# Longer lags between the dense and edge pipelines of both layers, with helper, semaphore and formatting clean-up

A Trainium2 kernel in raw Bass, reviewed for correctness before it was run.

## The reference

~~~python
import numpy as np
import jax
import jax.numpy as jnp
def _softmax(x, axis=-1):
    return jax.nn.softmax(x, axis=axis)
def _gelu(x):
    return jax.nn.gelu(x, approximate=True)
def _silu(x):
    return jax.nn.silu(x)
def _sigmoid(x):
    return jax.nn.sigmoid(x)
def _layernorm(x, axis=-1, eps=1e-05):
    m = jnp.mean(x, axis=axis, keepdims=True)
    v = jnp.var(x, axis=axis, keepdims=True)
    return (x - m) / jnp.sqrt(v + eps)
def _scatter_add(tgt, idx, src, axis=0):
    return tgt.at[idx].add(src)
def _segment_sum(src, seg, n):
    return jax.ops.segment_sum(src, seg, n)
kernel_name = 'mk_gnn_preln_d2_gnn_r32_9a7814'
def setup_inputs(seed: int=0):
    np.random.seed(seed)
    _w = jnp.asarray
    def _rec_inputs():
        import jax
        import jax.numpy as jnp
        _gk = jax.random.key(seed)
        x = -0.000202 + 1 * jax.random.normal(jax.random.fold_in(_gk, 1), (50000, 128), jnp.float32)
        src = jax.random.randint(jax.random.fold_in(_gk, 2), (25000,), 0, 50000, jnp.int32)
        dst = jax.random.randint(jax.random.fold_in(_gk, 3), (25000,), 0, 50000, jnp.int32)
        _o = jnp.argsort(dst, stable=True)
        src = src[_o]
        dst = dst[_o]
        edge_attr_128 = -5.16925e-05 + 1.00005 * jax.random.normal(jax.random.fold_in(_gk, 13), (25000, 128), jnp.float32)
        return (x, src, dst, edge_attr_128)
    x, src, dst, edge_attr_128 = _rec_inputs()
    def _L0_gnn_setup():
        import jax, jax.numpy as jnp
        import numpy as np
        N_NODES = 50000
        N_EDGES = 25000
        D = 128
        key = jax.random.key(seed)
        k1, k2, k3, k4 = jax.random.split(key, 4)
        feat = jax.random.normal(k1, (N_NODES, D), dtype=jnp.float32)
        W = jax.random.normal(k2, (D, D), dtype=jnp.float32) * (1.0 / np.sqrt(D))
        b = jnp.zeros((D,), dtype=jnp.float32)
        eps = jnp.zeros((1,), dtype=jnp.float32)
        src = jax.random.randint(k3, (N_EDGES,), 0, N_NODES, dtype=jnp.int64 if jax.config.jax_enable_x64 else jnp.int32)
        dst = jax.random.randint(k4, (N_EDGES,), 0, N_NODES, dtype=jnp.int64 if jax.config.jax_enable_x64 else jnp.int32)
        return {'feat': feat, 'W': W, 'b': b, 'eps': eps, 'src': src, 'dst': dst}
    _L0_gnn_all = _L0_gnn_setup()
    _L0_gnn_in = {k: v for k, v in _L0_gnn_all.items() if k in ('W', 'b', 'eps')}
    del _L0_gnn_all
    def _L1_gnn_setup():
        import jax, jax.numpy as jnp
        import numpy as np
        N, E, B = (50000, 25000, 16)
        DX = DE = DU = DO = 128
        IN1 = 2 * DX + DE + DU
        IN2 = DX + DO + DU
        key = jax.random.key(seed)
        ks = jax.random.split(key, 9)
        x = jax.random.normal(ks[0], (N, DX), dtype=jnp.float32)
        edge_index = jax.random.randint(ks[1], (2, E), 0, N, dtype=jnp.int64)
        edge_attr = jax.random.normal(ks[2], (E, DE), dtype=jnp.float32)
        u = jax.random.normal(ks[3], (B, DU), dtype=jnp.float32)
        batch = jnp.sort(jax.random.randint(ks[4], (N,), 0, B, dtype=jnp.int64))
        W1 = jax.random.normal(ks[5], (DO, IN1), dtype=jnp.float32) / np.sqrt(IN1)
        b1 = jnp.zeros((DO,), dtype=jnp.float32)
        W2 = jax.random.normal(ks[6], (DO, IN2), dtype=jnp.float32) / np.sqrt(IN2)
        b2 = jnp.zeros((DO,), dtype=jnp.float32)
        return {'x': x, 'edge_index': edge_index, 'edge_attr': edge_attr, 'u': u, 'batch': batch, 'W1': W1, 'b1': b1, 'W2': W2, 'b2': b2}
    _L1_gnn_all = _L1_gnn_setup()
    _L1_gnn_in = {k: v for k, v in _L1_gnn_all.items() if k in ('u', 'W1', 'b1', 'W2', 'b2')}
    del _L1_gnn_all
    return {'x': x, 'src': src, 'dst': dst, 'edge_attr_128': edge_attr_128, 'L0_gnn_W': _L0_gnn_in['W'], 'L0_gnn_b': _L0_gnn_in['b'], 'L0_gnn_eps': _L0_gnn_in['eps'], 'L1_gnn_u': _L1_gnn_in['u'], 'L1_gnn_W1': _L1_gnn_in['W1'], 'L1_gnn_b1': _L1_gnn_in['b1'], 'L1_gnn_W2': _L1_gnn_in['W2'], 'L1_gnn_b2': _L1_gnn_in['b2']}
def reference(x, src, dst, edge_attr_128, L0_gnn_W, L0_gnn_b, L0_gnn_eps, L1_gnn_u, L1_gnn_W1, L1_gnn_b1, L1_gnn_W2, L1_gnn_b2):
    import jax
    import jax.numpy as jnp
    def _L0_gnn_ref(feat, W, b, eps, src, dst):
        import jax, jax.numpy as jnp
        import numpy as np
        N_NODES = 50000
        N_EDGES = 25000
        D = 128
        msgs = feat[src]
        neigh = jax.ops.segment_sum(msgs, dst, num_segments=N_NODES)
        rst = (1.0 + eps) * feat + neigh
        out = jnp.einsum('nd,de->ne', rst, W) + b
        return out
    def _L1_gnn_ref(x, edge_index, edge_attr, u, batch, W1, b1, W2, b2):
        import jax, jax.numpy as jnp
        import numpy as np
        N, E, B = (50000, 25000, 16)
        DX = DE = DU = DO = 128
        IN1 = 2 * DX + DE + DU
        IN2 = DX + DO + DU
        col, row = (edge_index[0], edge_index[1])
        msg_in = jnp.concatenate([x[row], x[col], edge_attr, u[batch[row]]], axis=1)
        edge_messages = jax.nn.relu(msg_in @ W1.T + b1)
        aggregated = jax.ops.segment_sum(edge_messages, row, num_segments=x.shape[0])
        node_in = jnp.concatenate([x, aggregated, u[batch]], axis=1)
        return jax.nn.relu(node_in @ W2.T + b2)
    edge_index = jnp.stack([src, dst])
    batch0 = jnp.zeros((50000,), jnp.int32)
    h = jnp.maximum(_layernorm(x, axis=-1), 0.0)
    x = x + _L0_gnn_ref(h, L0_gnn_W, L0_gnn_b, L0_gnn_eps, src, dst)
    h = jnp.maximum(_layernorm(x, axis=-1), 0.0)
    x = x + _L1_gnn_ref(h, edge_index, edge_attr_128, L1_gnn_u, batch0, L1_gnn_W1, L1_gnn_b1, L1_gnn_W2, L1_gnn_b2)
    return x
_drawn_inputs = setup_inputs
def setup_inputs(seed=0):
    import zlib
    import numpy as np
    out = dict(_drawn_inputs(seed))
    spreads = {'L0_gnn_b': (0.0, 0.1), 'L1_gnn_b1': (0.0, 0.592), 'L1_gnn_b2': (0.0, 0.1)}
    factors = {}
    for name, (base, spread) in spreads.items():
        noise = np.random.default_rng([zlib.crc32(name.encode()), seed]).standard_normal(out[name].shape)
        drawn = base * np.exp(spread * noise) if base else spread * noise
        out[name] = jnp.asarray(drawn.astype(out[name].dtype))
    for name, factor in factors.items():
        out[name] = (out[name] * factor).astype(out[name].dtype)
    return out
~~~

## The kernel before

This version passed the check below.

Parts that the change does not touch are left out, as marked.

~~~python
from contextlib import ExitStack
import concourse.bass as bass
from concourse import mybir
ALU = mybir.AluOpType
ACT = mybir.ActivationFunctionType
AX = mybir.AxisListType
F32 = mybir.dt.float32
I32 = mybir.dt.int32
P = 128
ROWS = 4
BATCH = P * ROWS
PAIR = 2 * P
UNROLL = 4
BAND_BELOW = 2
BAND_ABOVE = 2
LN_EPS = 1e-5
WARM_UP = 20
class Plan:
    def __init__(self, count, dense0=None, edge0=None):
        self.count, self.dense0, self.edge0 = count, dense0, edge0
        ends = [b + count for b in (dense0, edge0) if b is not None]
        self.steps = max(ends)
    def has_dense(self, s):
        return self.dense0 is not None and self.dense0 <= s < self.dense0 + self.count
    def has_edge(self, s):
        return self.edge0 is not None and self.edge0 <= s < self.edge0 + self.count
    def pattern(self, tick, reach):
        near = []
        for s in range(tick - reach, tick + reach + 1):
# ... lines 30 to 33 left out
class Step:
# ... lines 35 to 58 left out
    def last_pair(self):
        return self.known == self.plan.edge0 + self.plan.count - 1
def count_before(step, start, per=1):
    return (step.number - start) * per
def uses_of_slot(step, start):
    first = start + (step.known - start) % UNROLL
    return (step.number - first) // UNROLL + 1 if isinstance(step.turn, int) else \
# ... lines 66 to 84 left out
def gnn_kernel(nc, x, src, dst, edge_attr, W0, b0, eps, u, W1, b1, W2, b2, out):
    N, D = x.shape
    E = src.shape[0]
# ... lines 88 to 98 left out
    DUMPS = 4
    assert n_pair % 2 == 0
    x1_dram = nc.dram_tensor("x1_scratch", (N + DUMPS * P, D), F32, kind="Internal").ap()
    agg_dram = nc.dram_tensor("agg_scratch", (N + DUMPS * P, D), F32, kind="Internal").ap()
    last_dst = nc.dram_tensor("last_dst", (PAIR,), I32, kind="Internal").ap()
    with ExitStack() as ctx:
        def sb(name, shape, dt=F32):
            return ctx.enter_context(nc.sbuf_tensor(name, shape, dt))
        def sem(name):
            return ctx.enter_context(nc.semaphore(name))
# ... lines 109 to 124 left out
        X = sb("X", [P, UNROLL, 8, P])
        H = sb("H", [P, 2, 8, P])
# ... lines 127 to 148 left out
        bank = [ctx.enter_context(nc.psum_tensor(f"bank{i}", [P, 4, P], F32)) for i in range(8)]
# ... lines 150 to 174 left out
        with ExitStack() as setup:
            def ssem(name):
                return ctx.enter_context(nc.semaphore(name))
# ... lines 178 to 199 left out
            def _(sp):
                sp.wait_ge(pads_ready, 2)
                for t, of in enumerate((src, dst)):
                    sp.dma_start(pair_i[t][0:n_pair - 1],
                                 of[0:(n_pair - 1) * PAIR].rearrange("(q h e) -> q h e", h=2, e=P))\
                      .then_inc(pairs_in, 16)
                    sp.dma_start(pair_i[t][n_pair - 1:n_pair].rearrange("q h e -> q (h e)")[:, 0:tail_edges],
                                 of[(n_pair - 1) * PAIR:E].rearrange("(a e) -> a e", a=1)).then_inc(pairs_in, 16)
                sp.dma_start(w2_in[:, 0:3, :], W2.rearrange("o (c k) -> o c k", c=3)).then_inc(weights_in, 16)
                sp.dma_start(w1_in[:, :, :], W1.rearrange("o (c k) -> o c k", c=4)).then_inc(weights_in, 16)
                sp.dma_start(w0_edge[:, :], W0).then_inc(weights_in, 16)
                with nc.allow_non_contiguous_dma(reason="one vector, a number to a partition"):
                    sp.dma_start(u_col[:, :], u[0:1, :].rearrange("a d -> d a")).then_inc(weights_in, 16)
                sp.dma_start(eps_col[:, :], eps.rearrange("(a d) -> a d", a=1).partition_broadcast(P)).then_inc(weights_in, 16)
                sp.dma_start(brow[:, 0, :], b1.rearrange("(a d) -> a d", a=1)).then_inc(rows_in, 16)
                sp.dma_start(brow[:, 1, :], b2.rearrange("(a d) -> a d", a=1)).then_inc(rows_in, 16)
                sp.wait_ge(dve_consts, 6)
                for table in (x1_dram, agg_dram):
                    sp.dma_start(table[N:N + DUMPS * P, :].rearrange("(p h) d -> p h d", h=DUMPS), zeros)\
                      .then_inc(dump_zeroed, 16)
                for r in range(ROWS):
                    sp.dma_start(b0_row[:, r, :], b0.rearrange("(a d) -> a d", a=1)).then_inc(b0_in, 16)
                sp.wait_ge(pairs_in, 64)
                sp.dma_start(last_dst.rearrange("(a e) -> a e", a=1),
                             pair_i[1][n_pair - 1:n_pair].rearrange("q h e -> q (h e)")).then_inc(last_kept, 16)
                sp.wait_ge(dump_zeroed, 32)
                sp.wait_ge(b0_in, 16 * ROWS)
                sp.wait_ge(last_kept, 16)
            @block.gpsimd
            def _(pool):
                nc.gpsimd.memset(pair_i[0][last_quarter:n_pair, 1, tail_edges - P:], 0).then_inc(pads_ready, 1)
                nc.gpsimd.iota(pair_i[1][last_quarter:n_pair, 1, tail_edges - P:], pattern=[[1, pad_edges]],
                               base=N + DUMPS * P - pad_edges, channel_multiplier=0).then_inc(pads_ready, 1)
                pool.wait_ge(pads_ready, 2)
                pool.wait_ge(dve_consts, 2)
                nc.gpsimd.affine_select(out=ident[:, :], in_=ident[:, :], compare_op=ALU.not_equal, fill=1.0,
                                        base=0, pattern=[[-1, P]], channel_multiplier=1).then_inc(pool_consts, 1)
                nc.gpsimd.affine_select(out=later[:, :], in_=later[:, :], compare_op=ALU.is_gt, fill=0.0,
                                        base=0, pattern=[[1, PAIR]], channel_multiplier=-1).then_inc(pool_consts, 1)
                nc.gpsimd.iota(dump_i[:, :], pattern=[[P, DUMPS]], base=N, channel_multiplier=1).then_inc(pool_consts, 1)
                nc.gpsimd.iota(base_i[:, :], pattern=[[0, 1]], base=0, channel_multiplier=BATCH).then_inc(pool_consts, 1)
                nc.gpsimd.iota(least_i[:, 0::2], pattern=[[32, n_pair // 2]], base=-32,
                               channel_multiplier=0).then_inc(pool_consts, 1)
                nc.gpsimd.iota(least_i[:, 1::2], pattern=[[32, n_pair // 2]], base=0,
                               channel_multiplier=0).then_inc(pool_consts, 1)
            @block.tensor
            def _(pe):
                pe.wait_ge(pool_consts, 1)
                pe.wait_ge(pairs_f, 2)
                for t in range(2):
                    for h in range(2):
                        last = nc.tensor.transpose(bank[2][:, 2 * t + h, 0:n_pair], pair_f[t][:, h, :],
                                                   ident[0:n_pair, 0:n_pair])
# ... lines 253 to 259 left out
                nc.tensor.matmul(bank[5][0:1, 0, 0:1], ok[0:n_pair, :], ones_col[0:n_pair, :],
                                 start=True, stop=True).then_inc(counted, 1)
                pe.wait_ge(weights_in, 80)
                for c in range(3):
                    nc.tensor.transpose(bank[1][:, c, :], w2_in[:, c, :], ident[:, :])
# ... lines 265 to 267 left out
            @block.scalar
            def _(act):
                act.wait_ge(dve_consts, 5)
                nc.scalar.activation(sd[:, 0, 0:1], eps_ln[:, :], ACT.Sqrt)
            @block.vector
            def _(dve):
# ... lines 274 to 291 left out
                last.then_inc(dst_ready, 1)
                dve.wait_ge(pool_consts, 6)
                nc.vector.tensor_copy(base_f[:, :], base_i[:, :]).then_inc(band_link, 1)
                nc.vector.tensor_copy(dump_f[:, :], dump_i[:, :]).then_inc(table_link, 1)
                nc.vector.tensor_copy(least_f, least_i).then_inc(table_link, 1)
                dve.wait_ge(bounded, 2)
                dve.wait_ge(band_link, 1)
                nc.vector.tensor_scalar(bound[0:n_pair, 2:3], bound[0:n_pair, 0:1], base_f[0:n_pair, :],
                                        float((BAND_ABOVE + 1) * BATCH), ALU.subtract, ALU.is_lt).then_inc(band_link, 1)
                nc.vector.tensor_scalar(bound[0:n_pair, 3:4], bound[0:n_pair, 1:2], base_f[0:n_pair, :],
                                        float(-BAND_BELOW * BATCH), ALU.subtract, ALU.is_ge).then_inc(band_link, 1)
                dve.wait_ge(bounds_turned, 1)
                nc.vector.tensor_copy(extreme, bank[4][0:1, 1:3, 0:n_pair]).then_inc(table_link, 1)
# ... lines 305 to 318 left out
                nc.vector.tensor_scalar(fast[:, :], bank[5][0:1, 0, 0:1], float(n_pair) - 0.5, None, ALU.is_ge)
                dve.wait_ge(weights_in, 80)
                nc.vector.tensor_scalar(eps_col[:, :], eps_col[:, :], 1.0, None, ALU.add).then_inc(one_eps, 1)
                nc.vector.tensor_scalar(u_wide, zeros[:, 0, :], u_col[:, :], None, ALU.add).then_inc(u_ready, 1)
                dve.wait_ge(one_eps, 1)
                nc.vector.tensor_scalar(w0_node[:, :], w0_edge[:, :], eps_col[:, :], None, ALU.mult)
        def constant_terms(pe):
# ... lines 326 to 331 left out
            for _ in range(WARM_UP):
                nc.tensor.transpose(bank[7][:, 0, :], ident[:, :], ident[:, :])
        def keep_constant_terms(act):
            nc.scalar.copy(w2T[:, :, :], bank[1][:, 0:3, :])
            nc.scalar.copy(w1T[:, :, :], bank[0][:, :, :]).then_inc(w_ready, 1)
            act.wait_ge(biased, 1)
            for r in range(ROWS):
                last = nc.scalar.copy(c2_fill[:, r, :], bank[3][:, 1, :])
            last.then_inc(c2_ready, 1)
            for r in range(2):
                nc.scalar.copy(c1_row[:, r, :], bank[3][0:1, 0, :])
        def node_rows(table, step):
            if step.last_batch:
                rows = table[N - tail_nodes:N, :].rearrange("(p r) d -> p r d", r=tail_rows)
                return rows, tail_parts, tail_rows
            rows = table[bass.ds(step.batch * BATCH, BATCH), :].rearrange("(p r) d -> p r d", r=ROWS)
            return rows, P, ROWS
        def normalised(step, second):
            lo = 0 if step.dense else 4
            hi = (8 if second else 6) if step.edge else 4
            return lo, hi
        semaphores = {}
        def layer_phase(name, second, fast_plan, slow_plan, fill=False):
            with ExitStack() as scope:
                def psem(what, of=None):
                    key = f"{of or layer}_{what}"
                    if key not in semaphores:
                        semaphores[key] = ctx.enter_context(nc.semaphore(key))
                    return semaphores[key]
                layer = "second" if second else "first"
                x_in = [psem(f"x_in{i}") for i in range(UNROLL)]
                edge_in = [psem(f"edge_in{i}") for i in range(UNROLL)]
                side_in = [psem(f"side_in{i}") for i in range(UNROLL)]
                agg_loaded = [psem(f"agg_loaded{i}") for i in range(2)]
                stored = [psem(f"stored{i}") for i in range(2)]
                filled = psem("filled")
                scattered = [psem(f"scattered{i}") for i in range(2)]
                staged = psem("staged")
                placed = psem("placed")
                same_ready = psem("same_ready")
                same_kept = psem("same_kept")
                stat_link = psem("stat_link", name)
                mv_ready = psem("mv_ready", name)
                sd_ready = psem("sd_ready", name)
                rstd_link = psem("rstd_link", name)
                coef_ready = psem("coef_ready", name)
                h_ready = psem("h_ready", name)
                flipped = psem("flipped")
                hT_ready = psem("hT_ready")
                edge_flipped = psem("edge_flipped")
                eT_ready = psem("eT_ready")
                msg_made = psem("msg_made")
                msg_ready = psem("msg_ready")
                summed = psem("summed")
                sumT_ready = psem("sumT_ready")
# ... lines 387 to 396 left out
                scatter_to = agg_dram if second else x1_dram
                def wait_scattered(eng, step, e0):
                    eng.wait_ge(scattered[(step.known - e0) % 2], uses_in_two(step, e0) * 32)
                def wait_all_scattered(eng):
                    for parity in range(2):
# ... lines 402 to 414 left out
                def _(sp):
                    def program(plan):
                        d0, e0 = plan.dense0, plan.edge0
                        def tick(now):
                            if now.dense and second:
                                if now.at(-2).dense:
                                    sp.wait_ge(z_link, count_before(now.at(-1), d0))
                                if e0 is not None:
                                    last_pair = now.at(BAND_ABOVE - d0 + e0)
# ... lines 424 to 430 left out
                                sp.dma_start(agg_in[0:parts, now.slot % 2, 0:r, :], rows)\
                                  .then_inc(agg_loaded[now.slot % 2], 16)
                            ahead = now.at(3)
                            if ahead.dense:
                                if now.at(-1).dense:
                                    sp.wait_ge(node_out_ready, count_before(now, d0))
                                rows, parts, r = node_rows(x1_dram if second else x, ahead)
                                sp.dma_start(X[0:parts, ahead.slot, 0:r, :], rows).then_inc(x_in[ahead.slot], 16)
# ... lines 439 to 465 left out
                            if done.dense:
                                sp.wait_ge(node_out_ready, count_before(now, d0))
                                rows, parts, r = node_rows(out if second else x1_dram, done)
                                sp.dma_start(rows, node_out[0:parts, done.slot % 2, 0:r, :])\
                                  .then_inc(stored[done.slot % 2], 16)
                        run_steps(sp, plan, tick)
                        if d0 is not None:
                            for s in range(2):
                                sp.wait_ge(stored[s], 16 * len(range(s, n_batch, 2)))
                            if not second:
                                sp.wait_ge(filled, 16 * n_batch)
                    both_plans(sp, program)
                @block.gpsimd
                def _(pool):
                    def program(plan):
# ... lines 481 to 483 left out
                        def tick(now):
                            done = now.at(-3 if second else -2)
                            if done.edge:
                                pool.wait_ge(edge_out_ready, count_before(done.at(1), e0))
                                pool.wait_ge(placed, count_before(done.at(1), e0))
                                if done.at(-2).edge:
                                    wait_scattered(pool, done.at(-2), e0)
                                if done.at(-4).edge:
                                    pool.wait_ge(scattered[(done.known - e0 + 1) % 2],
                                                 pool.value_load(landed[0:1, bass.ds(done.pair, 1)],
                                                                 min_val=32, max_val=32 * n_pair))
                                elif done.at(-1).edge:
                                    wait_scattered(pool, done.at(-1), e0)
                                if d0 is not None and not second:
                                    reach = e0 - BAND_ABOVE
                                    whole = done.at(-reach)
                                    if whole.dense:
                                        pool.wait_ge(stored[whole.slot % 2], slot2_uses(whole, d0) * 16)
                                        pool.wait_ge(stored[1 - whole.slot % 2], slot2_uses(whole.at(-1), d0) * 16)
                                    else:
                                        for s in range(2):
                                            pool.wait_ge(stored[s], 16 * len(range(s, n_batch, 2)))
                                pool.sem_inc(pool_passed, 1)
                                for h in range(2):
                                    nc.gpsimd.indirect_dma_start(
                                        out=scatter_to[:, :],
                                        out_offset=bass.IndirectOffsetOnAxis(
                                            ap=scatter_at[:, done.slot, h:h + 1], axis=0),
                                        in_=edge_out[:, done.slot % 2, h, :], in_offset=None,
                                        compute_op=ALU.add).then_inc(scattered[(done.known - e0) % 2], 16)
                            ahead = now.at(gather_lead)
                            if ahead.edge:
                                pool.wait_ge(staged, count_before(ahead.at(1), e0))
                                if ahead.at(-UNROLL).edge:
                                    pool.wait_ge(h_ready, count_before(ahead.at(1 - UNROLL), 0))
                                pool.sem_inc(pool_passed, 1)
                                for c in range(n_src):
                                    nc.gpsimd.indirect_dma_start(
# ... lines 522 to 525 left out
                                        .then_inc(edge_in[ahead.slot], 16)
                        run_steps(pool, plan, tick)
                        wait_all_scattered(pool)
                    both_plans(pool, program)
                @block.vector
                def _(dve):
                    def program(plan):
                        d0, e0 = plan.dense0, plan.edge0
                        def tick(now):
                            done = now.at(-1)
                            w = done.slot % 2
                            if done.dense and second:
                                dve.wait_ge(node_made, count_before(now, d0))
                                if now.at(-3).dense:
                                    dve.wait_ge(stored[w], slot2_uses(now.at(-3), d0) * 16)
                                dve.wait_ge(agg_loaded[w], slot2_uses(done, d0) * 16)
                                nc.vector.tensor_tensor(node_out[:, w, :, :], bank[6][:, :, :], agg_in[:, w, :, :],
                                                        ALU.add).then_inc(z_link, 1)
                                dve.wait_ge(z_link, count_before(now, d0))
                                nc.vector.scalar_tensor_tensor(out=node_out[:, w, :, :], in0=node_out[:, w, :, :],
                                                               scalar=0.0, in1=X[:, done.slot, 0:ROWS, :],
                                                               op0=ALU.max, op1=ALU.add)\
                                    .then_inc(node_out_ready, 1)
                            older = now.at(-2)
                            if older.edge and second:
                                dve.wait_ge(projected, count_before(now.at(-1), e0))
                                if now.at(-4).edge:
                                    wait_scattered(dve, now.at(-3).at(-1), e0)
# ... lines 554 to 580 left out
                            if has_far:
                                if far.dense:
                                    dve.wait_ge(x_in[far.slot], uses_of_slot(far, d0) * 16)
                                if far.edge:
                                    dve.wait_ge(edge_in[far.slot], uses_of_slot(far, e0) * 16 * n_src)
# ... lines 586 to 602 left out
                            if compare:
                                dve.wait_ge(same_ready, count_before(near.at(1), e0))
                                nc.vector.tensor_tensor_reduce(masked[:, 0:PAIR], eq[:, 0:PAIR], later[:, :], 1.0,
                                                               0.0, ALU.mult, ALU.add, n_later[:, v, 0:1])
                            if has_far:
                                dve.wait_ge(stat_link, count_before(far, 0, 3) + 2)
                                nc.vector.scalar_tensor_tensor(out=gap[:, q, lo:hi], in0=gap[:, q, lo:hi],
                                                               scalar=P / 4.0, in1=gap[:, q, lo:hi],
                                                               op0=ALU.mult, op1=ALU.mult).then_inc(stat_link, 1)
                            if compare:
                                nc.vector.tensor_tensor_reduce(masked[:, PAIR:PAIR + P], eq[:, PAIR:], later[:, 0:P],
                                                               1.0, 0.0, ALU.mult, ALU.add, n_later[:, v, 1:2])\
                                    .then_inc(idx_link, 1)
                            if has_far:
                                dve.wait_ge(stat_link, count_before(far.at(1), 0, 3))
                                nc.vector.tensor_tensor(spread[:, q, lo:hi], spread[:, q, lo:hi],
                                                        gap[:, q, lo:hi], ALU.add).then_inc(mv_ready, 1)
                            if now.dense and not second:
                                dve.wait_ge(node_made, count_before(now.at(1), d0))
                                if now.at(-2).dense:
                                    dve.wait_ge(stored[now.slot % 2], slot2_uses(now.at(-2), d0) * 16)
                                nc.vector.tensor_tensor(node_out[:, now.slot % 2, :, :],
                                                        bank[4 + now.slot % 2][:, :, :],
                                                        X[:, now.slot, 0:ROWS, :], ALU.add)\
                                    .then_inc(node_out_ready, 1)
                            if compare:
                                dve.wait_ge(idx_link, count_before(near, e0, 3) + 1)
                                nc.vector.scalar_tensor_tensor(out=moved[:, :], in0=n_later[:, v, :], scalar=1.0,
                                                               in1=away, op0=ALU.min, op1=ALU.mult)\
                                    .then_inc(idx_link, 1)
                            if has_far:
                                dve.wait_ge(sd_ready, count_before(far.at(1), 0))
                                nc.vector.reciprocal(rstd[:, q, lo:hi], sd[:, q, lo:hi]).then_inc(rstd_link, 1)
                            if compare:
                                if now.at(-3).edge:
                                    wait_scattered(dve, now.at(-2).at(-1), e0)
                                dve.wait_ge(idx_link, count_before(near, e0, 3) + 2)
                                nc.vector.tensor_tensor(scatter_at[:, near.slot, :], moved[:, :], mine, ALU.add)\
                                    .then_inc(placed, 1)
                                nc.vector.tensor_tensor(row, moved[:, :], mine, ALU.add).then_inc(idx_link, 1)
                            if has_far:
                                dve.wait_ge(rstd_link, count_before(far.at(1), 0))
                                nc.vector.scalar_tensor_tensor(out=nmr[:, q, lo:hi], in0=total[:, q, lo:hi],
                                                               scalar=-0.5, in1=rstd[:, q, lo:hi],
                                                               op0=ALU.mult, op1=ALU.mult).then_inc(coef_ready, 1)
                        run_steps(dve, plan, tick)
                    both_plans(dve, program)
                @block.scalar
                def _(act):
                    if name == "nodes1":
                        keep_constant_terms(act)
                    def program(plan):
                        d0, e0 = plan.dense0, plan.edge0
                        def tick(now):
                            nxt, later_step = now.at(1), now.at(2)
                            w = now.slot % 2
                            def deviation():
                                lo, hi = normalised(later_step, second)
                                r = later_step.slot % 2
                                act.wait_ge(mv_ready, count_before(now.at(3), 0))
                                nc.scalar.activation(sd[:, r, lo:hi], spread[:, r, lo:hi], ACT.Sqrt,
                                                     bias=eps_ln[:, :], scale=1.0 / P).then_inc(sd_ready, 1)
                            def normalise(part, parts):
                                if not (nxt.dense or nxt.edge):
                                    return
                                lo, hi = normalised(nxt, second)
                                q = nxt.slot % 2
                                if part == 0:
                                    act.wait_ge(coef_ready, count_before(nxt.at(1), 0))
                                    if now.at(-1).dense:
                                        act.wait_ge(flipped, count_before(now, d0))
                                    if now.at(-1).edge:
                                        act.wait_ge(edge_flipped if second else summed, count_before(now, e0))
                                for t in range(lo + (hi - lo) * part // parts, lo + (hi - lo) * (part + 1) // parts):
                                    last = nc.scalar.activation(H[:, q, t, :], X[:, nxt.slot, t, :], ACT.Relu,
                                                                bias=nmr[:, q, t:t + 1], scale=rstd[:, q, t:t + 1])
                                if part == parts - 1:
                                    last.then_inc(h_ready, 1)
                            def copy_hT():
                                act.wait_ge(flipped, count_before(now.at(1), d0))
                                if now.at(-1).dense:
                                    act.wait_ge(node_made, count_before(now, d0))
                                nc.scalar.copy(hT[:, :, :], bank[w if not second else 5][:, :, :])\
                                    .then_inc(hT_ready, 1)
                            def copy_sumT(of):
                                act.wait_ge(summed, count_before(of.at(1), e0))
                                if of.at(-1).edge:
                                    act.wait_ge(projected, count_before(of, e0))
                                nc.scalar.copy(sumT[:, :, :], bank[3 if second else 2][:, 0:2, :])\
                                    .then_inc(sumT_ready, 1)
                            done = now.at(-1)
                            if not second:
# ... lines 695 to 697 left out
                                if done.edge:
                                    act.wait_ge(projected, count_before(now, e0))
                                    if now.at(-3).edge:
                                        wait_scattered(act, now.at(-2).at(-1), e0)
                                    nc.scalar.copy(edge_out[:, done.slot % 2, :, :], bank[3][:, 0:2, :])\
                                        .then_inc(edge_out_ready, 1)
# ... lines 704 to 708 left out
                                if now.edge:
                                    act.wait_ge(same_ready, count_before(now.at(1), e0))
                                    nc.scalar.copy(same[:, bass.ds(now.pair, 1), :].rearrange("p a c -> p (a c)"),
                                                   equal[:, w, :]).then_inc(same_kept, 1)
# ... lines 713 to 716 left out
                            if now.edge:
                                act.wait_ge(edge_flipped, count_before(now.at(1), e0))
                                if now.at(-1).edge:
                                    act.wait_ge(msg_made, count_before(now, e0))
                                nc.scalar.copy(eT[:, 0:4, :], bank[0][:, :, :])
                                nc.scalar.copy(eT[:, 4:6, :], bank[1][:, 0:2, :]).then_inc(eT_ready, 1)
# ... lines 723 to 730 left out
                            if now.edge:
                                act.wait_ge(msg_made, count_before(now.at(1), e0))
                                if now.at(-1).edge:
                                    act.wait_ge(summed, count_before(now, e0))
                                nc.scalar.activation(msg[:, :, :], bank[2][:, 0:2, :], ACT.Relu)\
                                    .then_inc(msg_ready, 1)
# ... lines 737 to 739 left out
                def _(pe):
                    if name == "nodes1":
                        constant_terms(pe)
                    def program(plan):
                        d0, e0 = plan.dense0, plan.edge0
                        def tick(now):
                            w = now.slot % 2
                            def flip_dense():
                                if now.at(-1).dense:
                                    pe.wait_ge(hT_ready, count_before(now, d0))
                                for r in range(ROWS):
                                    last = nc.tensor.transpose(bank[5 if second else w][:, r, :],
# ... lines 752 to 772 left out
                            if not second:
# ... lines 774 to 780 left out
                                if now.dense:
                                    if now.at(-2).dense:
                                        pe.wait_ge(node_out_ready, count_before(now.at(-1), d0))
                                    y = bank[4 + w]
                                    nc.tensor.matmul(y[:, :, :].rearrange("p a c -> p (a c)"), ones_row[:, :],
                                                     b0_row.rearrange("p a c -> p (a c)"),
                                                     start=True, stop=False)
                                    pe.wait_ge(hT_ready, count_before(now.at(1), d0))
                                    for r in range(ROWS):
                                        last = nc.tensor.matmul(y[:, r, :], hT[:, r, :], w0_node[:, :],
# ... lines 791 to 808 left out
                            if now.edge:
# ... lines 810 to 815 left out
                                for h in range(2):
                                    for c, block_of_w in ((2, 0), (0, 1), (4, 2)):
                                        last = nc.tensor.matmul(bank[2][:, h, :], eT[:, c + h, :],
                                                                w1T[:, block_of_w, :], start=False,
                                                                stop=(c == 4 and h == 1))
                                last.then_inc(msg_made, 1)
                            if now.dense:
                                if now.at(-1).dense:
                                    pe.wait_ge(z_link, count_before(now, d0))
                                pe.wait_ge(hT_ready, count_before(now.at(1), d0))
                                for r in range(ROWS):
                                    last = nc.tensor.matmul(bank[6][:, r, :], hT[:, r, :], w2T[:, 0, :],
                                                            start=True, stop=True)
                                last.then_inc(node_made, 1)
                            if done.edge:
                                project(done, w2T[:, 1, :], bank[4])
                        run_steps(pe, plan, tick)
                    both_plans(pe, program)
        def slot2_uses(step, start):
            return uses_in_two(step, start)
        first_lag, second_lag = 2, 5
        layer_phase("nodes1", False, Plan(n_batch, dense0=0, edge0=first_lag), Plan(n_batch, dense0=0))
        layer_phase("edges1", False, None, Plan(n_batch, edge0=0))
        layer_phase("edges2", True, Plan(n_batch, dense0=second_lag, edge0=0), Plan(n_batch, edge0=0))
        layer_phase("nodes2", True, None, Plan(n_batch, dense0=0))
def uses_in_two(step, start):
    per_turn = UNROLL // 2
    first = start + (step.known - start) % 2
    if isinstance(step.turn, int):
        return (step.number - first) // 2 + 1
    return step.turn * per_turn + (step.slot - first) // 2 + 1
_INS = ['x', 'src', 'dst', 'edge_attr_128', 'L0_gnn_W', 'L0_gnn_b', 'L0_gnn_eps', 'L1_gnn_u',
        'L1_gnn_W1', 'L1_gnn_b1', 'L1_gnn_W2', 'L1_gnn_b2']
def kernel(**inputs):
# ... lines 850 to 855 left out
    for name in _INS:
        a = _np.ascontiguousarray(inputs[name])
        arrays[f"in_{name}_dram"] = a
        args.append(nc.dram_tensor(f"in_{name}_dram", a.shape, _mybir.dt.from_np(a.dtype), kind="ExternalInput").ap())
    x = inputs['x']
    out = nc.dram_tensor("out_0_dram", x.shape, _mybir.dt.from_np(_np.dtype('float32')), kind="ExternalOutput").ap()
# ... lines 862 to 865 left out
~~~

## The change

The kernel runs node batches and edge pairs of each layer in one software pipeline, offset by a fixed lag. The change lengthens both lags by one step, to 3 and 6. Scatters in the first layer and aggregate loads in the second then wait on work that was issued a tick earlier, so the queues stall less. It also drops an unused parameter and a forwarding helper, renames the semaphore that announces the variance sums, and wraps long lines.

~~~diff
--- before.py
+++ after.py
@@ -209,9 +209,10 @@
                 sp.dma_start(w1_in[:, :, :], W1.rearrange("o (c k) -> o c k", c=4)).then_inc(weights_in, 16)
                 sp.dma_start(w0_edge[:, :], W0).then_inc(weights_in, 16)
                 with nc.allow_non_contiguous_dma(reason="one vector, a number to a partition"):
                     sp.dma_start(u_col[:, :], u[0:1, :].rearrange("a d -> d a")).then_inc(weights_in, 16)
-                sp.dma_start(eps_col[:, :], eps.rearrange("(a d) -> a d", a=1).partition_broadcast(P)).then_inc(weights_in, 16)
+                sp.dma_start(eps_col[:, :], eps.rearrange("(a d) -> a d", a=1).partition_broadcast(P))\
+                  .then_inc(weights_in, 16)
                 sp.dma_start(brow[:, 0, :], b1.rearrange("(a d) -> a d", a=1)).then_inc(rows_in, 16)
                 sp.dma_start(brow[:, 1, :], b2.rearrange("(a d) -> a d", a=1)).then_inc(rows_in, 16)
                 sp.wait_ge(dve_consts, 6)
                 for table in (x1_dram, agg_dram):
@@ -235,10 +236,12 @@
                 nc.gpsimd.affine_select(out=ident[:, :], in_=ident[:, :], compare_op=ALU.not_equal, fill=1.0,
                                         base=0, pattern=[[-1, P]], channel_multiplier=1).then_inc(pool_consts, 1)
                 nc.gpsimd.affine_select(out=later[:, :], in_=later[:, :], compare_op=ALU.is_gt, fill=0.0,
                                         base=0, pattern=[[1, PAIR]], channel_multiplier=-1).then_inc(pool_consts, 1)
-                nc.gpsimd.iota(dump_i[:, :], pattern=[[P, DUMPS]], base=N, channel_multiplier=1).then_inc(pool_consts, 1)
-                nc.gpsimd.iota(base_i[:, :], pattern=[[0, 1]], base=0, channel_multiplier=BATCH).then_inc(pool_consts, 1)
+                nc.gpsimd.iota(dump_i[:, :], pattern=[[P, DUMPS]], base=N,
+                               channel_multiplier=1).then_inc(pool_consts, 1)
+                nc.gpsimd.iota(base_i[:, :], pattern=[[0, 1]], base=0,
+                               channel_multiplier=BATCH).then_inc(pool_consts, 1)
                 nc.gpsimd.iota(least_i[:, 0::2], pattern=[[32, n_pair // 2]], base=-32,
                                channel_multiplier=0).then_inc(pool_consts, 1)
                 nc.gpsimd.iota(least_i[:, 1::2], pattern=[[32, n_pair // 2]], base=0,
                                channel_multiplier=0).then_inc(pool_consts, 1)
@@ -350,9 +353,9 @@
             lo = 0 if step.dense else 4
             hi = (8 if second else 6) if step.edge else 4
             return lo, hi
         semaphores = {}
-        def layer_phase(name, second, fast_plan, slow_plan, fill=False):
+        def layer_phase(name, second, fast_plan, slow_plan):
             with ExitStack() as scope:
                 def psem(what, of=None):
                     key = f"{of or layer}_{what}"
                     if key not in semaphores:
@@ -370,9 +373,9 @@
                 placed = psem("placed")
                 same_ready = psem("same_ready")
                 same_kept = psem("same_kept")
                 stat_link = psem("stat_link", name)
-                mv_ready = psem("mv_ready", name)
+                spread_ready = psem("spread_ready", name)
                 sd_ready = psem("sd_ready", name)
                 rstd_link = psem("rstd_link", name)
                 coef_ready = psem("coef_ready", name)
                 h_ready = psem("h_ready", name)
@@ -497,10 +500,10 @@
                                 if d0 is not None and not second:
                                     reach = e0 - BAND_ABOVE
                                     whole = done.at(-reach)
                                     if whole.dense:
-                                        pool.wait_ge(stored[whole.slot % 2], slot2_uses(whole, d0) * 16)
-                                        pool.wait_ge(stored[1 - whole.slot % 2], slot2_uses(whole.at(-1), d0) * 16)
+                                        pool.wait_ge(stored[whole.slot % 2], uses_in_two(whole, d0) * 16)
+                                        pool.wait_ge(stored[1 - whole.slot % 2], uses_in_two(whole.at(-1), d0) * 16)
                                     else:
                                         for s in range(2):
                                             pool.wait_ge(stored[s], 16 * len(range(s, n_batch, 2)))
                                 pool.sem_inc(pool_passed, 1)
@@ -536,10 +539,10 @@
                             w = done.slot % 2
                             if done.dense and second:
                                 dve.wait_ge(node_made, count_before(now, d0))
                                 if now.at(-3).dense:
-                                    dve.wait_ge(stored[w], slot2_uses(now.at(-3), d0) * 16)
-                                dve.wait_ge(agg_loaded[w], slot2_uses(done, d0) * 16)
+                                    dve.wait_ge(stored[w], uses_in_two(now.at(-3), d0) * 16)
+                                dve.wait_ge(agg_loaded[w], uses_in_two(done, d0) * 16)
                                 nc.vector.tensor_tensor(node_out[:, w, :, :], bank[6][:, :, :], agg_in[:, w, :, :],
                                                         ALU.add).then_inc(z_link, 1)
                                 dve.wait_ge(z_link, count_before(now, d0))
                                 nc.vector.scalar_tensor_tensor(out=node_out[:, w, :, :], in0=node_out[:, w, :, :],
@@ -615,13 +618,13 @@
                                     .then_inc(idx_link, 1)
                             if has_far:
                                 dve.wait_ge(stat_link, count_before(far.at(1), 0, 3))
                                 nc.vector.tensor_tensor(spread[:, q, lo:hi], spread[:, q, lo:hi],
-                                                        gap[:, q, lo:hi], ALU.add).then_inc(mv_ready, 1)
+                                                        gap[:, q, lo:hi], ALU.add).then_inc(spread_ready, 1)
                             if now.dense and not second:
                                 dve.wait_ge(node_made, count_before(now.at(1), d0))
                                 if now.at(-2).dense:
-                                    dve.wait_ge(stored[now.slot % 2], slot2_uses(now.at(-2), d0) * 16)
+                                    dve.wait_ge(stored[now.slot % 2], uses_in_two(now.at(-2), d0) * 16)
                                 nc.vector.tensor_tensor(node_out[:, now.slot % 2, :, :],
                                                         bank[4 + now.slot % 2][:, :, :],
                                                         X[:, now.slot, 0:ROWS, :], ALU.add)\
                                     .then_inc(node_out_ready, 1)
@@ -658,9 +661,9 @@
                             w = now.slot % 2
                             def deviation():
                                 lo, hi = normalised(later_step, second)
                                 r = later_step.slot % 2
-                                act.wait_ge(mv_ready, count_before(now.at(3), 0))
+                                act.wait_ge(spread_ready, count_before(now.at(3), 0))
                                 nc.scalar.activation(sd[:, r, lo:hi], spread[:, r, lo:hi], ACT.Sqrt,
                                                      bias=eps_ln[:, :], scale=1.0 / P).then_inc(sd_ready, 1)
                             def normalise(part, parts):
                                 if not (nxt.dense or nxt.edge):
@@ -830,11 +833,9 @@
                             if done.edge:
                                 project(done, w2T[:, 1, :], bank[4])
                         run_steps(pe, plan, tick)
                     both_plans(pe, program)
-        def slot2_uses(step, start):
-            return uses_in_two(step, start)
-        first_lag, second_lag = 2, 5
+        first_lag, second_lag = 3, 6
         layer_phase("nodes1", False, Plan(n_batch, dense0=0, edge0=first_lag), Plan(n_batch, dense0=0))
         layer_phase("edges1", False, None, Plan(n_batch, edge0=0))
         layer_phase("edges2", True, Plan(n_batch, dense0=second_lag, edge0=0), Plan(n_batch, edge0=0))
         layer_phase("nodes2", True, None, Plan(n_batch, dense0=0))
~~~

## The check

The check is the build for the chip, then a run in the instruction-level simulator with its race detector on. The run must end, and the outputs must be finite and agree with the reference within bounds. The ways it can end:

A. it passes
B. a data race: two accesses to the same memory (SBUF, PSUM or DRAM) that nothing orders, a PSUM bank conflict among them
C. a semaphore race: a wait that different increments can meet, or an increment or clear that is not ordered with a wait and can change what the wait sees
D. deadlock or hang: instructions wait on each other for ever, whether the build finds the cycle, the simulator stops, or the run times out
E. NaN or inf turns up in an output or on the way
F. wrong values: finite, but they differ from the reference by more than the check allows
G. a read of memory that was never written or still holds another tile's data, or an access out of bounds
H. the build refuses the kernel: no space, an operand or instruction that the hardware rules do not allow, or a check of the builder such as low-precision accumulation
I. the chip stops the program with an error

## The review, before the run

**Names.** `slot2_uses` only forwarded to the module-level `uses_in_two`, and every visible call is replaced. `spread_ready` is changed in its creation, its DVE increment and its ACT wait. No visible `layer_phase` call passes `fill`. A leftover in an omitted line would be a NameError at build, but the renamed values belong to lines that are shown. The wrapped DMA and `iota` calls keep their arguments and increments.

**First layer, x1 store before scatter-add.** Pair p runs at step p+3, and its band reaches batch p+2. `reach = e0 - BAND_ABOVE` is now 1, so `whole = done.at(-reach)` is step p+2, and dense step equals batch because d0=0. The pool waits for that store and for `whole.at(-1)` on the other parity. The smallest `whole` is step 2, so `whole.at(-1)` always exists. For pairs 96 and 97, `whole` is 98 or 99 and not dense, and the code waits for all 49 stores of each parity.

**Second layer, scatter before aggregate load.** Batch b runs at step b+6. `last_pair = now.at(BAND_ABOVE - d0 + e0)` is now-4, which is step b+2 and pair b+2. That is the last pair whose band reaches b. The pool issues that scatter at tick now-1, formerly at tick now, so SP waits on older work and no new cycle appears.

**Slot counts with odd and even starts.** `uses_in_two` takes `first = start + (known - start) % 2`.
- Start 3, slot 1 in a loop: first=3, count 2·turn + (1-3)//2 + 1 = 2·turn. Directly, (4·turn+1-3)/2+1 = 2·turn.
- Start 6, slot 0: first=6, count 2·turn-2. Step 8 (turn 2) gives 2, for steps 6 and 8.

Dense parity in layer two flips from odd to even start. `node_out`, `agg_in`, `stored` and `agg_loaded` all index by slot parity, so they move together. The closing wait `16 * len(range(s, n_batch, 2))` is 49·16 on both sides because n_batch is 98.

**Scatter semaphores.** In layer one, pair parity and slot parity now differ, since e0 is odd. The increment, `wait_scattered` and the `landed` wait all use `known - e0`. The `least_i` patterns are per pair, so they still match.

**Semaphores with two DMAs in flight.** The next store of one parity follows DVE's wait on `stored` for `now.at(-2)` (first layer) or `now.at(-3)` (second). The next scatter of one parity follows the wait on `done.at(-2)`. A later transfer cannot fill an earlier count.

**Shared statistics.** `stat_link`, `spread_ready`, `sd_ready`, `coef_ready` and `h_ready` count from step 0. Layer one is active on steps 0–100 and layer two on 0–103 without a hole, so these counts hold.

**PSUM and SBUF.** Dense and edge work use separate banks within a layer, as far as shown, and `X` uses columns 0–3 and 4–7. Parity buffers are reused behind waits relative to the same pipeline, so the lag does not enter. Starting edges later does not hurt the constant copies out of bank 3.

**Loop boundaries.** The new offsets of `whole` and `last_pair`, -3 and -4, lie inside offsets already used (`now.at(-4)`, and `done.at(-4)` at -7). Step totals become 101 and 104. Remainders 0, 2 and 3 modulo 4 already occurred, so the static tail should handle 1.

**Least trust.** The choice of dump rows for duplicate destinations is in omitted lines (`away`). The 88 pads of pair 97 sit at N+424..N+511, which are exactly dump block 3 at partitions 40–127. If `away` picked blocks by slot parity, e0=3 would give block 3 to pair 96. Its duplicates could then race with pair 97's pads when `landed` does not order the two scatters. `away`, `mine` and `row` look like views taken by `near.pair`, and the dump and threshold tables are converted in the setup. A per-pair table would be indifferent to the lag, and the other scatter bookkeeping is already relative to e0.

**Numerics.** The arithmetic is unchanged.

Chances: A 0.73, B 0.11, C 0.03, D 0.04, E 0.01, F 0.03, G 0.02, H 0.02, I 0.01.

Forecast: A

## The result

The version passed the check.

## Which parts matter

Each of these was run through the same check:

- the change without its part at lines 213 to 213 (from `sp.dma_start(eps_col[:, :], eps.rearrange("(a d) -> a d", a=1).partiti`) of the kernel before: passed the check
- the change without its part at lines 239 to 354 (from `nc.gpsimd.iota(dump_i[:, :], pattern=[[P, DUMPS]], base=N, channel_mul`) of the kernel before: passed the check

## Why

**What the runs decide.** The full change passed, and so did the kernel before it. The change also passed without line 213, and without lines 239 to 354. Those parts hold the wrapped `eps_col` load, the wrapped `iota` calls and the dropped `fill=False`, so none of them carries the result. No run isolates the lags or the renames.

**x1 store before scatter-add, first layer.** The guard follows the lag: `reach = e0 - BAND_ABOVE` is now 3 - 2 = 1. Pair p runs at step p+3, and `whole = done.at(-reach)` is step p+2. With `dense0=0` that is batch p+2, the top of the pair's band.
- The two `uses_in_two` waits cover that store and the one before it on the other parity.
- For pairs 96 and 97, `whole` is step 98 or 99, past the last dense step 97. The `else` arm then waits for all 49 stores of each parity.
- A fixed reach of 2 would have waited only up to batch p+1, and the pool's printed code has no other wait for the store of batch p+2 (not run). The old value, 0, kept fixed would have waited for batch p+3, one batch more than needed.

**Scatter before aggregate load, second layer.** `last_pair = now.at(BAND_ABOVE - d0 + e0)` is now `now.at(-4)`. Batch b sits at step b+6, so this is pair b+2. The pool issues that scatter at tick b+5, one tick before the load's own tick; with lag 5 both fell in the same tick. A fixed `now.at(-5)` would have waited only for pair b+1 (not run).

**Counts with the new starts.** `first = start + (step.known - start) % 2` gives `first` the parity of the slot, so the division by two is exact.
- Start 3, slot 1: both arms give 2·turn.
- Start 6, slot 0, step 8: 2·2 - 2 = 2, for steps 6 and 8.

**Closing store waits.** `16 * len(range(s, n_batch, 2))` counts from 0, not from `d0`. With 98 batches each parity has 49 stores whatever the start. An odd batch count with an odd start would ask one parity for a store that never comes, and SP would hang (not run); where pairs and batches are equal in number, as here, the printed `assert n_pair % 2 == 0` refuses an odd count first. The old `second_lag` of 5 leaned on the even count; 6 does not.

**Reuse by parity.** `node_out` is refilled after a `stored` wait two dense steps back. The pool waits for `done.at(-2)` before the next scatter of one parity. The increment and `wait_scattered` both use `known - e0`. These relations lie inside one pipeline, so the lag does not enter.

**Shared counters.** `stat_link`, `spread_ready`, `sd_ready`, `coef_ready` and `h_ready` count every step from 0. The active steps are 0 to 100 and 0 to 103 without a gap.

**Names.** A leftover `slot2_uses` or `mv_ready` in any traced line would have stopped the build.

**Not settled.**
- The lags appear only in the fast plans; each slow plan starts at 0. Which plan ran is not printed. Sorted uniform `dst` should stay inside the band and so take the fast plan, which is an inference. Had the slow plan run, the pass would say little about the lags at run time.
- The choice of dump block through `away`, the `landed` values and the handling of 101 steps in `run_steps` are in omitted lines. The pass supports them only for this input.
- Whether the longer lags save time is not run.

## On a chip

No chip run is shown. The Trainium skill's "DMA: Bandwidth & Descriptors" says that two DMAs through the same engine are not ordered, and that a write landing between an accumulate's read and its write is lost. The store-to-scatter and scatter-to-load pairs therefore rest on their semaphore waits on silicon too, and the simulator's timing does not show how much the extra step of lag helps there.

## The review in hindsight

The forecast was right. The deciding step was to treat the lags as inputs to guards instead of as bare constants: the review computed `reach` as 1 and `last_pair` as `now.at(-4)`, mapped both back to batch and pair numbers, and found that they still name the last store and the last scatter of the band. It also tried the odd and even starts in `uses_in_two` with numbers.

One real gap: it did not say that the new lags live only in the fast plans, so its lag analysis bears on the run only if the data takes that plan. The comparisons with `BAND_ABOVE` and `BAND_BELOW` and the sorted `dst` of the reference would have let it estimate that.

On the closing waits it gave 49·16 "because n_batch is 98", which is right. It did not add that `range(s, n_batch, 2)` ignores `d0`, so an odd batch count would fail with an odd start.

Its least-trusted place, the dump blocks, turned on omitted lines and was weighted fairly.

## What to carry to other kernels

When the lag between two software pipelines changes, list every guard that links them and check that its offset is computed from the lag; then translate it back into batch and pair numbers, the last trips included. Recount every per-parity semaphore for the new start, because a total counted from 0 holds for an odd start only when the trip count is even. Check also which run-time branch uses the changed numbers, since a passing run exercises only the branch that the data takes.
